# A change to a kernel

A Trainium2 kernel in Tile. Each change is traced through the code before it is run; then its result is given, and at the end why.

## The reference

~~~python
import numpy as np
import jax
import jax.numpy as jnp
def _softmax(x, axis=-1):
    return jax.nn.softmax(x, axis=axis)
def _gelu(x):
    return jax.nn.gelu(x, approximate=True)
def _silu(x):
    return jax.nn.silu(x)
def _sigmoid(x):
    return jax.nn.sigmoid(x)
def _layernorm(x, axis=-1, eps=1e-5):
    m = jnp.mean(x, axis=axis, keepdims=True)
    v = jnp.var(x, axis=axis, keepdims=True)
    return (x - m) / jnp.sqrt(v + eps)
def _scatter_add(tgt, idx, src, axis=0):
    return tgt.at[idx].add(src)
def _segment_sum(src, seg, n):
    return jax.ops.segment_sum(src, seg, n)
kernel_name = 'mk_conv_preact_d2_conv_nchw48_bc757a'
def setup_inputs(seed: int = 0):
    np.random.seed(seed)
    _w = jnp.asarray
    def _rec_inputs():
        import jax
        import jax.numpy as jnp
        _gk = jax.random.key(seed)
        x = -0.0004039 + 1 * jax.random.normal(jax.random.fold_in(_gk, 1), (32, 48, 64, 128), jnp.float32)
        return x
    x = _rec_inputs()
    def _L0_conv_setup():
        import jax, jax.numpy as jnp
        import numpy as np
        B, C, H, W = (32, 48, 64, 128)
        K = 5
        def _conv1d(x, w, b):
            y = jax.lax.conv_general_dilated(x, w, window_strides=(1,), padding=[(2, 2)], dimension_numbers=('NCH', 'OIH', 'NCH'))
            return y + b[None, :, None]
        key = jax.random.key(seed)
        ks = jax.random.split(key, 7)
        s = 0.02
        return {'x': jax.random.normal(ks[0], (B, C, H, W), dtype=jnp.float32), 'down_w': jax.random.normal(ks[1], (C, C, K), dtype=jnp.float32) * s, 'down_b': jax.random.normal(ks[2], (C,), dtype=jnp.float32) * s, 'right_w': jax.random.normal(ks[3], (C, C, K), dtype=jnp.float32) * s, 'right_b': jax.random.normal(ks[4], (C,), dtype=jnp.float32) * s, 'left_w': jax.random.normal(ks[5], (C, C, K), dtype=jnp.float32) * s, 'left_b': jax.random.normal(ks[6], (C,), dtype=jnp.float32) * s}
    _L0_conv_all = _L0_conv_setup()
    _L0_conv_in = {k: v for k, v in _L0_conv_all.items() if k in ('down_w', 'down_b', 'right_w', 'right_b', 'left_w', 'left_b', )}
    del _L0_conv_all
    def _L1_conv_setup():
        import jax, jax.numpy as jnp
        import numpy as np
        B, C, H, W = (32, 48, 64, 128)
        K = 5
        def _conv1d(x, w, b):
            y = jax.lax.conv_general_dilated(x, w, window_strides=(1,), padding=[(2, 2)], dimension_numbers=('NCH', 'OIH', 'NCH'))
            return y + b[None, :, None]
        key = jax.random.key(seed)
        ks = jax.random.split(key, 7)
        s = 0.02
        return {'x': jax.random.normal(ks[0], (B, C, H, W), dtype=jnp.float32), 'down_w': jax.random.normal(ks[1], (C, C, K), dtype=jnp.float32) * s, 'down_b': jax.random.normal(ks[2], (C,), dtype=jnp.float32) * s, 'right_w': jax.random.normal(ks[3], (C, C, K), dtype=jnp.float32) * s, 'right_b': jax.random.normal(ks[4], (C,), dtype=jnp.float32) * s, 'left_w': jax.random.normal(ks[5], (C, C, K), dtype=jnp.float32) * s, 'left_b': jax.random.normal(ks[6], (C,), dtype=jnp.float32) * s}
    _L1_conv_all = _L1_conv_setup()
    _L1_conv_in = {k: v for k, v in _L1_conv_all.items() if k in ('down_w', 'down_b', 'right_w', 'right_b', 'left_w', 'left_b', )}
    del _L1_conv_all
    return {
        "x": x,
        "L0_conv_down_w": _L0_conv_in["down_w"],
        "L0_conv_down_b": _L0_conv_in["down_b"],
        "L0_conv_right_w": _L0_conv_in["right_w"],
        "L0_conv_right_b": _L0_conv_in["right_b"],
        "L0_conv_left_w": _L0_conv_in["left_w"],
        "L0_conv_left_b": _L0_conv_in["left_b"],
        "L1_conv_down_w": _L1_conv_in["down_w"],
        "L1_conv_down_b": _L1_conv_in["down_b"],
        "L1_conv_right_w": _L1_conv_in["right_w"],
        "L1_conv_right_b": _L1_conv_in["right_b"],
        "L1_conv_left_w": _L1_conv_in["left_w"],
        "L1_conv_left_b": _L1_conv_in["left_b"],
    }
def reference(x, L0_conv_down_w, L0_conv_down_b, L0_conv_right_w, L0_conv_right_b, L0_conv_left_w, L0_conv_left_b, L1_conv_down_w, L1_conv_down_b, L1_conv_right_w, L1_conv_right_b, L1_conv_left_w, L1_conv_left_b):
    import jax
    import jax.numpy as jnp
    def _L0_conv_ref(x, down_w, down_b, right_w, right_b, left_w, left_b):
        import jax, jax.numpy as jnp
        import numpy as np
        B, C, H, W = (32, 48, 64, 128)
        K = 5
        def _conv1d(x, w, b):
            y = jax.lax.conv_general_dilated(x, w, window_strides=(1,), padding=[(2, 2)], dimension_numbers=('NCH', 'OIH', 'NCH'))
            return y + b[None, :, None]
        Bb, Cc, Hh, Ww = x.shape
        def step(w, b):
            def f(carry, inp):
                nxt = inp + _conv1d(carry, w, b)
                return (nxt, nxt)
            return f
        xs = jnp.moveaxis(x, 2, 0)
        d0 = xs[0]
        _, d_rest = jax.lax.scan(step(down_w, down_b), d0, xs[1:])
        D = jnp.concatenate([d0[None], d_rest], 0)
        seq = jnp.concatenate([D[Hh - 3::-1], D[Hh - 1:Hh]], 0)
        u0 = D[Hh - 1]
        _, u_rest = jax.lax.scan(step(down_w, down_b), u0, seq)
        U = jnp.concatenate([u0[None], u_rest], 0)[::-1]
        ws = jnp.moveaxis(jnp.moveaxis(U, 0, 2), 3, 0)
        r0 = ws[0]
        _, r_rest = jax.lax.scan(step(right_w, right_b), r0, ws[1:])
        R = jnp.concatenate([r0[None], r_rest], 0)
        l0 = R[Ww - 1]
        _, l_rest = jax.lax.scan(step(left_w, left_b), l0, R[Ww - 2::-1])
        L = jnp.concatenate([l0[None], l_rest], 0)[::-1]
        return jnp.moveaxis(L, 0, 3)
    def _L1_conv_ref(x, down_w, down_b, right_w, right_b, left_w, left_b):
        import jax, jax.numpy as jnp
        import numpy as np
        B, C, H, W = (32, 48, 64, 128)
        K = 5
        def _conv1d(x, w, b):
            y = jax.lax.conv_general_dilated(x, w, window_strides=(1,), padding=[(2, 2)], dimension_numbers=('NCH', 'OIH', 'NCH'))
            return y + b[None, :, None]
        Bb, Cc, Hh, Ww = x.shape
        def step(w, b):
            def f(carry, inp):
                nxt = inp + _conv1d(carry, w, b)
                return (nxt, nxt)
            return f
        xs = jnp.moveaxis(x, 2, 0)
        d0 = xs[0]
        _, d_rest = jax.lax.scan(step(down_w, down_b), d0, xs[1:])
        D = jnp.concatenate([d0[None], d_rest], 0)
        seq = jnp.concatenate([D[Hh - 3::-1], D[Hh - 1:Hh]], 0)
        u0 = D[Hh - 1]
        _, u_rest = jax.lax.scan(step(down_w, down_b), u0, seq)
        U = jnp.concatenate([u0[None], u_rest], 0)[::-1]
        ws = jnp.moveaxis(jnp.moveaxis(U, 0, 2), 3, 0)
        r0 = ws[0]
        _, r_rest = jax.lax.scan(step(right_w, right_b), r0, ws[1:])
        R = jnp.concatenate([r0[None], r_rest], 0)
        l0 = R[Ww - 1]
        _, l_rest = jax.lax.scan(step(left_w, left_b), l0, R[Ww - 2::-1])
        L = jnp.concatenate([l0[None], l_rest], 0)[::-1]
        return jnp.moveaxis(L, 0, 3)
    def _gn(v, G=16, eps=1e-5):
        B_, C_, H_, W_ = v.shape
        g = v.reshape(B_, G, C_ // G, H_, W_)
        m = jnp.mean(g, axis=(2, 3, 4), keepdims=True)
        s = jnp.var(g, axis=(2, 3, 4), keepdims=True)
        return ((g - m) / jnp.sqrt(s + eps)).reshape(v.shape)
    def _ln_c(v, eps=1e-6):
        m = jnp.mean(v, axis=1, keepdims=True)
        s = jnp.var(v, axis=1, keepdims=True)
        return (v - m) / jnp.sqrt(s + eps)
    def _ln_t(v, eps=1e-5):
        m = jnp.mean(v, axis=-1, keepdims=True)
        s = jnp.var(v, axis=-1, keepdims=True)
        return (v - m) / jnp.sqrt(s + eps)
    def _to_tokens(v):
        B_, C_, H_, W_ = v.shape
        return v.reshape(B_, C_, H_ * W_).transpose(0, 2, 1)
    def _from_tokens(t, like):
        B_, C_, H_, W_ = like.shape
        return t.transpose(0, 2, 1).reshape(B_, C_, H_, W_)
    x = x + _L0_conv_ref(_gn(x), L0_conv_down_w, L0_conv_down_b, L0_conv_right_w, L0_conv_right_b, L0_conv_left_w, L0_conv_left_b)
    x = x + _L1_conv_ref(_gn(x), L1_conv_down_w, L1_conv_down_b, L1_conv_right_w, L1_conv_right_b, L1_conv_left_w, L1_conv_left_b)
    return x
~~~

## The kernel

This version passes the check below. Parts that the changes do not touch are left out, as marked.

~~~python
from contextlib import ExitStack
import concourse.bass as bass
import concourse.tile as tile
from concourse import mybir
from concourse._compat import with_exitstack
F32 = mybir.dt.float32
AF = mybir.ActivationFunctionType
ALU = mybir.AluOpType
C = 48
ODD = 64
P = ODD + C
TAPS = 5
GROUPS = 16
GN_EPS = 1e-5
SIDES = (slice(0, C), slice(ODD, ODD + C))
GB = 8
E8 = 8
FULL = 128
NG = E8 * C // FULL
NQ = 4
LOAD = 16
DOWN, RIGHT, LEFT = range(3)
PIECES = (
# ... lines 24 to 34 left out
PRODUCTS = (
# ... lines 36 to 45 left out
PHASES = (
# ... lines 47 to 60 left out
def kernel_body(
    ctx: ExitStack,
    tc: tile.TileContext,
    x: bass.AP,
    w: bass.AP,
# ... lines 66 to 68 left out
):
    nc = tc.nc
    B, _, H, W = x.shape
    NK = W // E8
    NH = H // E8
    KQ = NK // NQ
    WQ = W // NQ
    N = NK * GB
    RUN = KQ * GB
    LINE = E8 * RUN
    UNIT = NH * LINE
    SLOT = 2 * NG * UNIT
    HALF = H // 2
    NGRP = B // GB
    BN = 512
    NBN = H * W // (2 * BN)
    CHANNEL = H * W * GB
    PAD = 1024
    assert N == FULL and SLOT == NG * HALF * N and SLOT == 6 * UNIT
    cpool = ctx.enter_context(tc.tile_pool(name="cpool", bufs=1))
    stat_pool = ctx.enter_context(tc.tile_pool(name="stat", bufs=1))
    dram = ctx.enter_context(tc.tile_pool(name="dram", bufs=1, space=bass.MemoryType.DRAM))
    ps_step = ctx.enter_context(
        tc.tile_pool(name="ps_step", bufs=1, space=bass.MemoryType.PSUM)
    )
    ps_rows = ctx.enter_context(
        tc.tile_pool(name="ps_rows", bufs=1, space=bass.MemoryType.PSUM)
    )
    ps_stat = ctx.enter_context(
        tc.tile_pool(name="ps_stat", bufs=1, space=bass.MemoryType.PSUM)
    )
    def const(shape, name):
        return cpool.tile(shape, F32, tag=name, name=name)
    arena = const([FULL, 3 * SLOT + 4 * UNIT], "arena")
    slot = [arena[:, i * SLOT : (i + 1) * SLOT] for i in range(3)]
    stage = arena[:, 3 * SLOT :].rearrange("p (i n) -> p i n", i=4)
    wt = {k: const([FULL, NG, NG * FULL], f"w{k}") for k in ("right", "left")}
    downs = const([FULL, 2, NG, NG * FULL], "downs")
    wt |= {f"down{i}": downs[:, i] for i in range(2)}
    bd = const([FULL, NG, 2, 3], "bd")
    mask_sb = const([P, P], "mask_sb")
    maskp = const([P, NG, FULL], "maskp")
    mask_in = const([FULL, NG, P], "mask_in")
    last = const([FULL, NG * N], "last")
    junk = const([FULL, BN], "junk")
    def kept(name):
        return [
            dram.tile([C, CHANNEL + PAD], F32, tag=f"{name}{g}", name=f"{name}{g}")[:, 0:CHANNEL]
            for g in range(NGRP)
        ]
    source = [kept("xin"), kept("mid")]
    ups = [kept("upa"), kept("upb")]
    taps = [
        [dram.tile([C, TAPS, C], F32, tag=f"taps{i}{j}", name=f"taps{i}{j}") for j in range(3)]
        for i in range(2)
    ]
    spill = [
        dram.tile([2 * NG, FULL, UNIT], F32, tag=f"spill{i}", name=f"spill{i}")
        for i in range(4)
    ]
    HELD = (2, 1, 0)
    held = {
        j: dram.tile([C, 2 * CHANNEL // NQ], F32, tag=f"held{j}", name=f"held{j}") for j in HELD
    }
    def by_row(t, e, h0, h1):
        t = t.rearrange("c (i q a e n) -> e a c i q n", i=E8, q=NQ, a=NH, e=E8)[e, h0 // E8]
        return t[:, h0 % E8 : h0 % E8 + h1 - h0].rearrange("c i q n -> c (i q) n")
    def lines(t, h0, h1):
        t = t.rearrange("c (i q a n) -> a c i q n", i=E8, q=NQ, a=NH)[h0 // E8]
        return t[:, h0 % E8 : h0 % E8 + h1 - h0].rearrange("c i q n -> c (i q) n")
    def by_col(t, e, j):
        return t.rearrange("c (i q n) -> i q c n", i=E8, q=NQ)[e, j]
    def dma(dst, src, queue=None):
        (queue or nc.sync).dma_start(dst, src)
    tail = {}
    def in_order(fn, *args):
        traced = nc.cur_bb.bb.instructions
        n = len(traced)
        fn(*args)
        for ins in traced[n:]:
            if ins.engine in tail:
                tc.add_manual_dep(
                    ins,
                    tail[ins.engine].name,
                    mybir.DependencyInfo(
                        mybir.DependencyClass.NoSync, mybir.DependencyReason.DATA
                    ),
                    reason="in_order",
                )
            tail[ins.engine] = ins
    def pieces(o):
        return [(e, c0, c1, p0) for e, c0, c1, g, p0 in PIECES if g == o]
    coeffs = {}
    def slots(k):
        return (0, 1, 2) if k % 2 == 0 else (2, 1, 0)
    def load_weights(key: str, layer: int, way: int, dma=dma):
        t = taps[layer][way]
        for j in range(TAPS):
            d, si = divmod(TAPS - 1 - j, 2)
            dma(t[:, j], w[SIDES[si], layer, way, d, SIDES[0]])
        nc.gpsimd.memset(wt[key], 0.0)
        for e, c0, c1, i, p0 in PIECES:
            to = C * (e - TAPS // 2) - FULL * (i - 1)
            dma(
                wt[key][p0 : p0 + c1 - c0, i, to : to + TAPS * C],
                t[c0:c1].rearrange("c k m -> c (k m)"),
            )
    def load_constants(dma):
        dma(mask_sb, mask)
        for e, c0, c1, o, p0 in PIECES:
            dma(bd[p0 : p0 + c1 - c0, o], bias[c0:c1])
            dma(mask_in[p0 : p0 + c1 - c0, o], mask[c0:c1])
    def spread_masks():
        for e, c0, c1, o, p0 in PIECES:
            nc.gpsimd.tensor_copy(maskp[:, o, p0 : p0 + c1 - c0], mask_sb[:, c0:c1])
        nc.gpsimd.tensor_scalar(mask_in, mask_in, 2.0 / E8, None, ALU.mult)
    def stat_tile(shape, name, key):
        return stat_pool.tile(shape, F32, tag=name, name=f"{name}_{key}")
    def scaling(key, layer, g, averages, masks):
        n = len(masks)
        yield from averages(key)
        mean_p, var_p = averages.result
        def average(ps, rhs):
            for i in range(n):
                nc.tensor.matmul(ps, masks[i], rhs[:, i], start=i == 0, stop=i == n - 1)
        def expand(ps, rhs):
            for o in range(NG):
                nc.tensor.matmul(ps[:, o], maskp[:, o], rhs, start=True, stop=True)
        def small(name):
            return stat_tile([FULL, NG, GB], name, key)
        ps = ps_stat.tile([FULL, 2 * NG + 2, GB], F32, tag="ps_stat", name=f"ps_{key}")
        average(ps[0:P, 0], mean_p)
        yield
        mean_c = stat_tile([P, GB], "mean_c", key)
        nc.vector.tensor_copy(mean_c, ps[0:P, 0])
        yield
        expand(ps[:, 1 : 1 + NG], mean_c)
        yield
        mean = small("mean")
        nc.vector.tensor_copy(mean, ps[:, 1 : 1 + NG])
        at = mean if n > 1 else mean_c.unsqueeze(1)
        np_ = FULL if n > 1 else P
        spare = small("dev")
        dev = spare[0:np_, 0:n]
        nc.vector.tensor_tensor(dev, mean_p, at, ALU.subtract)
        nc.vector.tensor_tensor(dev, dev, dev, ALU.mult)
        nc.vector.tensor_tensor(dev, dev, var_p, ALU.add)
        yield
        average(ps[0:P, 1 + NG], dev)
        yield
        var_c = stat_tile([P, GB], "var_c", key)
        nc.vector.tensor_copy(var_c, ps[0:P, 1 + NG])
        yield
        expand(ps[:, 2 + NG :], var_c)
        yield
        var = small("var")
        nc.vector.tensor_scalar(var, ps[:, 2 + NG :], GN_EPS, None, ALU.add)
        std = small("std")
        nc.scalar.activation(std, var, AF.Sqrt)
        yield
        yield
        r0 = std
        nc.vector.reciprocal(r0, std)
        t0 = spare
        nc.vector.tensor_tensor(t0, var, r0, ALU.mult)
        nc.vector.tensor_tensor(t0, t0, r0, ALU.mult)
        yield
        nc.vector.tensor_scalar(t0, t0, -0.5, 1.5, ALU.mult, ALU.add)
        scale, offset = (
            stat_pool.tile(
                [FULL, NG, GB], F32, tag=f"{t}{layer}{g}", name=f"{t}{layer}{g}"
            )
            for t in ("scale", "offset")
        )
        nc.vector.tensor_tensor(scale, r0, t0, ALU.mult)
        nc.vector.scalar_tensor_tensor(offset, mean, -1.0, scale, ALU.mult, ALU.mult)
        coeffs[layer, g] = scale, offset
    class InputStats:
        def __init__(self, key, nv):
            self.nv = nv
            if nv:
                self.st = stat_tile([P, nv, NBN * 6], "bn", key)
            if nv < GB:
                self.sum, self.neg, self.dev2 = (
                    stat_tile([P, GB, NBN], f"{n}_x", key)[:, nv:] for n in ("sum", "neg", "dev2")
                )
        def take(self, i, nat, b):
            for n in range(nat.shape[-1] // BN):
                at = slice(6 * (i + n), 6 * (i + n + 1))
                nc.vector.bn_stats(self.st[:, b, at], nat[:, b, n * BN : (n + 1) * BN])
# ... lines 259 to 310 left out
        def __init__(self, key):
            self.st = stat_tile([FULL, NG * GB, NQ * 6], "bn", key)
        def take(self, j, g, nat, b):
            view = nat.rearrange("p (n b) -> p b n", b=GB)
            nc.vector.bn_stats(self.st[:, g * GB + b, 6 * j : 6 * (j + 1)], view[:, b])
        def __call__(self, key):
            mv = stat_tile([FULL, NG, GB, 2], "mv_r", key)
            for g in range(NG):
                for b in range(GB):
                    nc.vector.bn_aggr(mv[:, g, b], self.st[:, g * GB + b])
                yield
            self.result = mv[:, :, :, 0], mv[:, :, :, 1]
    class ResultStatsA:
        def __init__(self, key):
            self.sum, self.neg, self.dev2 = (
                stat_tile([FULL, NG * GB, NQ], n, key) for n in ("sum", "neg", "dev2")
            )
# ... lines 328 to 346 left out
        def __call__(self, key):
# ... lines 348 to 353 left out
            nc.vector.tensor_tensor(
                dev, dev, mean.unsqueeze(2).to_broadcast([FULL, NG * GB, NQ]), ALU.add
            )
            nc.vector.tensor_tensor(dev, dev, dev, ALU.mult)
            yield
            nc.vector.scalar_tensor_tensor(
                dev, self.dev2, 1.0 / n, dev, ALU.mult, ALU.add
            )
            var = stat_tile([FULL, NG * GB], "var_r", key)
            nc.vector.tensor_reduce(var, dev, mybir.AxisListType.X, ALU.add)
            nc.vector.tensor_scalar(var, var, 1.0 / NQ, None, ALU.mult)
            yield
            self.result = tuple(t.rearrange("p (g b) -> p g b", g=NG) for t in (mean, var))
    x_masks = [mask_sb]
    r_masks = [mask_in[:, g] for g in range(NG)]
    def take_in(g, h0, nat):
        n = nat.shape[-1] // W
        for s in range(2):
            h = h0 + s * n
            if n < E8:
                dma(
                    nat[SIDES[s]],
                    x[g * GB : (g + 1) * GB, :, h : h + n].rearrange("b c h w -> c b (h w)"),
                )
            else:
                for b in range(GB):
                    take_batch(g, b, h, s, nat)
    def take_batch(g, b, h, s, nat):
        n = nat.shape[-1] // W
        dma(nat[SIDES[s], b], x[g * GB + b, :, h : h + n].rearrange("c h w -> c (h w)"))
    def permute(nat, r0, perm, engines):
        rows = perm.shape[-1] // (W * GB)
        src = nat.rearrange("p b (r q k e) -> p r q e k b", q=NQ, k=KQ, e=E8)
        dst = perm.rearrange("p (r q e k b) -> p r q e k b", r=rows, q=NQ, e=E8, b=GB)
        for i in range(rows * NQ):
            r, q = divmod(i, NQ)
            eng = engines[i * len(engines) // (rows * NQ)]
            copy = eng.copy if eng is nc.scalar else eng.tensor_copy
            copy(dst[:, r, q], src[:, r0 + r, q])
    def put_out(g, h, perm, stride):
        n = perm.shape[-1] // (W * GB)
        for s in range(2):
            dma(
                lines(source[0][g], h + s * stride, h + s * stride + n),
                perm[SIDES[s]].rearrange("p (m n) -> p m n", n=LINE),
            )
    def row_views(k):
        return [slot[i].rearrange("p (o h n) -> p o h n", o=NG, h=HALF) for i in slots(k)]
    def row(k, h):
        return row_views(k)[h // HALF][:, :, h % HALF]
    def move_rows(k, h0, h1, to_dram):
        _, layer, g = PHASES[k]
        view = row_views(k)[h0 // HALF]
        t = (ups if to_dram else source)[layer][g]
        for h in range(h0, h1, E8):
            end = min(h1, h + E8)
            for o in range(NG):
                for e, c0, c1, p0 in pieces(o):
                    here = view[p0 : p0 + c1 - c0, o, h % HALF : h % HALF + end - h]
                    here = here.rearrange("p h (q n) -> p (h q) n", q=NQ)
                    there = by_row(t, e, h, end)[c0:c1]
                    if to_dram:
                        dma(there, here)
                    else:
                        dma(here, there)
    def scale_rows(k, h0, h1):
        _, layer, g = PHASES[k]
        scale, offset = coeffs[layer, g]
        view = row_views(k)[h0 // HALF][:, :, h0 % HALF : h0 % HALF + h1 - h0]
        view = view.rearrange("p o h (k b) -> p o b h k", b=GB)
        for b in range(GB):
            for o in range(NG):
                args = view[:, o, b], scale[:, o, b : b + 1], offset[:, o, b : b + 1]
                nc.scalar.activation(
                    args[0], args[0], AF.Identity, bias=args[2], scale=args[1]
                )
    def scale_at_once(k, h0, h1, eng):
        _, layer, g = PHASES[k]
        view = row_views(k)[h0 // HALF][:, :, h0 % HALF : h0 % HALF + h1 - h0]
        view = view.rearrange("p o h (k b) -> p o (h k) b", b=GB)
        for t, op in zip(coeffs[layer, g], (ALU.mult, ALU.add)):
            t = t.unsqueeze(2).to_broadcast([FULL, NG, (h1 - h0) * NK, GB])
            eng.tensor_tensor(view, view, t, op)
    UNITS = [(g, half) for g in range(NG) for half in range(2)]
    def quarter(k, j):
        return slot[slots(k)[j % 3]].rearrange("p (o s n) -> p s o n", s=2, o=NG)
    def load_unit(k, j, i, a0=0, a1=NH, e0=0, e1=E8, queue=None):
        _, layer, pair = PHASES[k]
        o, half = UNITS[i]
        part = slice(a0 * LINE, a1 * LINE)
        for e, c0, c1, p0 in pieces(o):
            if not e0 <= e < e1:
                continue
            dma(
                quarter(k, j)[p0 : p0 + c1 - c0, half, o, part],
                by_col(ups[layer][2 * pair + half], e, j)[c0:c1, part],
                queue,
            )
    def spill_unit(k, i, back):
        _, layer, pair = PHASES[k]
        o, half = UNITS[i]
        here, there = quarter(k, 0)[:, half, o], spill[2 * layer + pair][i]
        if back:
            dma(here, there)
        else:
            dma(there, here)
    HH = NH // 2
    def load_residual(k, j, i, nat):
        _, layer, pair = PHASES[k]
        if layer == 0:
            o, half = UNITS[i]
            t = source[0][2 * pair + half]
            for e, c0, c1, p0 in pieces(o):
                dma(nat[p0 : p0 + c1 - c0], by_col(t, e, j)[c0:c1])
            return
        o, r = divmod(i, 2)
        view = nat.rearrange("p (s n) -> p s n", s=2)
        part = slice(r * HH * LINE, (r + 1) * HH * LINE)
        for e, c0, c1, p0 in pieces(o):
            for s in range(2):
                dma(
                    view[p0 : p0 + c1 - c0, s],
                    by_col(source[1][2 * pair + s], e, j)[c0:c1, part],
                    nc.scalar,
                )
    def add_residual(k, j, i, nat):
        o, half = UNITS[i]
        unit = quarter(k, j)[:, half, o]
        nc.gpsimd.tensor_tensor(unit, unit, nat, ALU.add)
    def keep_result(k, j, i):
        _, layer, pair = PHASES[k]
        o, half = UNITS[i]
        for e, c0, c1, p0 in pieces(o):
            dma(
                by_col(source[1][2 * pair + half], e, j)[c0:c1],
                quarter(k, j)[p0 : p0 + c1 - c0, half, o],
            )
    def add_permuted(k, j, i, nat, perm, engines):
        o, r = divmod(i, 2)
        res = quarter(k, j)[:, :, o].rearrange(
            "p s (a e k b) -> p a s b k e", a=NH, e=E8, b=GB
        )[:, r * HH : (r + 1) * HH]
        inp = nat.rearrange("p (s a e k b) -> p a s b k e", s=2, a=HH, e=E8, b=GB)
        dst = perm.rearrange("p (a s b k e) -> p a s b k e", a=HH, s=2, b=GB, e=E8)
        for a in range(HH):
            for s in range(2):
                engines[(2 * a + s) % len(engines)].tensor_tensor(
                    dst[:, a, s], res[:, a, s], inp[:, a, s], ALU.add
                )
    def store_result(k, j, i, perm):
        pair = PHASES[k][2]
        o, r = divmod(i, 2)
        both = out[2 * pair * GB : 2 * (pair + 1) * GB]
        dst = both.rearrange("b c (a e) w -> e a c b w", e=E8)[..., j * WQ : (j + 1) * WQ]
        src = perm.rearrange("p (a b n) -> p a b n", a=HH, b=2 * GB)
        for a in range(HH):
            for e, c0, c1, p0 in pieces(o):
                to = nc.sync if a < HH // 2 else nc.scalar
                dma(dst[e, r * HH + a, c0:c1], src[p0 : p0 + c1 - c0, a], to)
    def hold_result(j, i, perm):
        o, r = divmod(i, 2)
        n = 2 * GB * WQ
        dst = held[j].rearrange("c (a e n) -> e c a n", e=E8, n=n)[:, :, r * HH : (r + 1) * HH]
        for e, c0, c1, p0 in pieces(o):
            dma(dst[e, c0:c1], perm[p0 : p0 + c1 - c0].rearrange("p (a n) -> p a n", n=n))
    def let_result(j, b, part):
        src = held[j][part].rearrange("c (h b n) -> b (c h) n", b=2 * GB, n=WQ)
        dst = out[b, part].rearrange("c h w -> (c h) w")
        dma(dst[:, j * WQ : (j + 1) * WQ], src[b])
    def step(key, weights, b_at, src, inp, dst, whole, part):
        ps = [
            ps_step.tile([FULL, N], F32, tag=f"step{o}", name=f"step{o}_{key}")
            for o in range(NG)
        ]
        left = [sum(1 for p in PRODUCTS if p[1] == o) for o in range(NG)]
        seen = [0] * NG
        for i, o, s in PRODUCTS:
            seen[o] += 1
            nc.tensor.matmul(
                part(whole(ps[o]), -s),
                weights[:, i, FULL * (o - NG * s - i + 1) : FULL * (o - NG * s - i + 2)],
                part(src(i), s),
                start=seen[o] == 1,
                stop=seen[o] == left[o],
            )
            if seen[o] == left[o]:
                layer, way = b_at
                nc.vector.scalar_tensor_tensor(
                    dst(o),
                    whole(ps[o]),
                    bd[:, o, layer, way : way + 1],
                    inp(o),
                    ALU.add,
                    ALU.add,
                )
    def row_step(k, h, prev, inp, name):
        _, layer, g = PHASES[k]
        def part(t, s):
            return t[:, max(0, s) * GB : N + min(0, s) * GB]
        step(
            f"{layer}{g}{name}{h}",
            wt[f"down{layer}"],
            (layer, DOWN),
            lambda i: prev[:, i],
            lambda o: inp[:, o],
            lambda o: row(k, h)[:, o],
            lambda ps: ps,
            part,
        )
    def col_step(k, way, v0, v1):
        _, layer, pair = PHASES[k]
        def col(v):
            kb, e = divmod(v, E8)
            j, kk = divmod(kb, KQ)
            view = slot[slots(k)[j % 3]].rearrange(
                "p (o m e k b) -> p o e k m b", o=NG, e=E8, k=KQ, b=GB
            )
            return lambda o: view[:, o, e, kk]
        def part(t, s):
            t = t.rearrange("p (s a) b -> p s a b", s=2)
            return t[:, :, max(0, s) : NH + min(0, s)] if s else t
        step(
            f"{layer}{pair}{'drl'[way]}{v1}",
            wt["right" if way == RIGHT else "left"],
            (layer, way),
            col(v0),
            col(v1),
            col(v1),
            lambda ps: ps.rearrange("p (m b) -> p m b", b=GB),
            part,
        )
    def scans(k):
        if PHASES[k][0] == "rows":
            for h in range(1, H):
                yield lambda h=h: row_step(k, h, row(k, h - 1), row(k, h), "d")
            end = last.rearrange("p (o n) -> p o n", o=NG)
            for h in range(H - 2, -1, -1):
                yield lambda h=h: row_step(
                    k, h, row(k, h + 1), row(k, h - 1) if h else end, "u"
                )
        else:
# ... lines 595 to 599 left out
    def at(t, fn, *args):
        agenda.append((t, len(agenda), fn, args))
    def spread(t, gen, every):
        def go(t):
            if next(gen, "end") != "end":
                at(t + every, go, t + every)
                agenda.sort(key=lambda a: a[:2])
        at(t, go, t)
    def plan_input(g, times, work, lag, nats, perms):
        stats = InputStats(f"x{g}", GB // 2 if g == 1 else 0)
        rows = nats[0].shape[-1] // W
        ahead, pieces_of = len(nats), rows * W // BN
        per = rows * W * GB // perms[0].shape[-1]
        for j, t in enumerate(times):
            nat = nats[j % ahead]
            if j == 0 and g > 1:
                at(t - 7, take_in, g, 0, nat)
            for i in range(per):
                perm, r = perms[i % len(perms)], i * rows // per
                at(t + i * work / per, permute, nat, r, perm, [nc.gpsimd])
                at(t + i * work / per + 4, put_out, g, 2 * rows * j + r, perm, rows)
            for b in range(stats.nv):
                at(t + lag + 1.25 * b, stats.take, pieces_of * j, nat, b)
            at(t + lag, stats.take_others, pieces_of * j, nat)
            if j + ahead < len(times):
                free = t + max(work, lag + 1.25 * stats.nv, 7)
                at(free, take_in, g, 2 * rows * (j + ahead), nat)
        spread(t + work + lag + (0, 0, 8, 5)[g], scaling(f"x{g}", 0, g, stats, x_masks), 1)
    def plan_rows(k, t0, prev):
# ... lines 629 to 642 left out
        for h0, h1 in zip(cuts, cuts[1:]):
            t = t0 + 2 * (H - 1) - h0
            if k == 0:
                t += 24 if h0 >= HALF else 40
            elif not following:
                t = t0 + 92 + 5 * (H - h1) / E8 + (34 if h1 <= HALF else 0)
            at(t, move_rows, k, h0, h1, True)
        at(
            t0 + H - 1,
            nc.gpsimd.tensor_copy,
            last.rearrange("p (o n) -> p o n", o=NG),
            row(k, H - 1),
        )
    def follows(k):
        _, layer, pair = PHASES[k]
        return PHASES[k - 1] == ("rows", layer, 2 * pair + 1)
    def plan_cols(k, t0, prev):
        _, layer, pair = PHASES[k]
        n = 2 * NG
        after = prev == "cols"
        for i in range(n):
            if follows(k) and UNITS[i][1] == 1:
                other = nc.scalar
                at(t0 - 31 + i, load_unit, k, 0, i, 4, NH, 0, E8, other)
                at(t0 - 13 + i, load_unit, k, 0, i, 2, 4, 0, E8, other)
                at(t0 - 6 + i / n, load_unit, k, 0, i, 1, 2, 0, E8, other)
# ... lines 669 to 677 left out
            at(t0 + 50 + 2 * i, load_unit, k, 3, i)
        final = k == len(PHASES) - 1
        left = t0 + W - 1
        end = left + W - 1
        for i in range(n):
            at(left + 64 + 2 * i, spill_unit, k, i, True)
        units = []
        for n_done, j in enumerate((3, 2, 1, 0)):
            every = 4.5
            if j == 0 and PHASES[k + 1 if not final else k][0] == "rows":
                every = 7
            units += [(left + 34 + 32 * n_done + every * i, j, i) for i in range(n)]
        stats = None
        if layer == 0:
            stats = ResultStatsV(f"r{2 * pair}"), ResultStatsA(f"r{2 * pair + 1}")
        tiles = [stage[:, i] for i in range(4)]
        nats, perms = (tiles, None) if layer == 0 else (tiles[0:2], tiles[2:4])
        if layer:
            nats.append(downs.rearrange("p i g n -> p (i g n)")[:, 0:UNIT])
        ahead = len(nats)
        for u, (t, j, i) in enumerate(units):
            nat = nats[u % ahead]
            o, half = UNITS[i]
            if u < ahead:
                at(left + 16, load_residual, k, j, i, nat)
            elif not (final and j == 0):
                at(units[u - ahead][0] + (3 if layer == 0 else 4.9), load_residual, k, j, i, nat)
            if layer == 0:
                at(t, add_residual, k, j, i, nat)
                at(t + 4, keep_result, k, j, i)
                unit = quarter(k, j)[:, half, o]
                if half == 0:
                    for b in range(GB):
                        at(t + 5 + b, stats[0].take, j, o, unit, b)
                else:
                    at(t + 1, stats[1].take, j, o, unit)
            elif not (final and j == 0):
                perm = perms[u % 2]
                at(t, add_permuted, k, j, i, nat, perm, [nc.gpsimd])
                if final or j not in held:
                    at(t + 5, store_result, k, j, i, perm)
                else:
                    at(t + 5, hold_result, j, i, perm)
        if layer == 0:
            t = units[-1][0] + 14
            g = 2 * pair
            spread(t, scaling(f"r{g}", 1, g, stats[0], r_masks), 1)
            spread(t + 20, scaling(f"r{g + 1}", 1, g + 1, stats[1], r_masks), 1)
        if layer and not final:
            for n in range(len(HELD) * 4 * GB):
                n_done, i = divmod(n, 4 * GB)
                part = slice(i % 2 * C // 2, (i % 2 + 1) * C // 2)
                at(end + 63 + 0.95 * n, let_result, HELD[n_done], i // 2, part)
        if final:
            at(left + 97, last_loads, k)
            at(end + 4, last_results, k)
    def last_tiles(k):
        s = slot[slots(k)[2]].rearrange("p (i n) -> p i n", i=2 * NG)
        return [s[:, i] for i in range(2 * NG)]
    def last_loads(k):
        for i, nat in enumerate(last_tiles(k)):
            load_residual(k, 0, i, nat)
    def last_results(k):
        for i, nat in enumerate(last_tiles(k)):
            o, r = divmod(i, 2)
            part = slice(r * HH * LINE, (r + 1) * HH * LINE)
            unit = quarter(k, 0)[:, :, o, part]
            nat = nat.rearrange("p (s n) -> p s n", s=2)
            nc.vector.tensor_tensor(unit, unit, nat, ALU.add)
            src = unit.rearrange("p s (a e k b) -> p a s b k e", a=HH, e=E8, b=GB)
            perm = stage[:, i % 4]
            dst = perm.rearrange("p (a s b k e) -> p a s b k e", a=HH, s=2, b=GB, e=E8)
            for a in range(HH):
                for s in range(2):
                    eng = (nc.scalar, nc.gpsimd, nc.vector)[(2 * a + s) % 8 % 3]
                    copy = eng.copy if eng is nc.scalar else eng.tensor_copy
                    copy(dst[:, a, s], src[:, a, s])
            store_result(k, 0, i, perm)
    starts = [0]
    for kind, *_ in PHASES:
        starts.append(starts[-1] + 2 * ((H if kind == "rows" else W) - 1))
    for k, (kind, layer, _) in enumerate(PHASES):
        (plan_rows if kind == "rows" else plan_cols)(k, starts[k], PHASES[k - 1][0])
    def wide_nat(i0, n):
        return arena[0:P, i0 : i0 + GB * n * W].rearrange("p (b m) -> p b m", b=GB)
    tiles = [stage[0:P, i] for i in range(4)]
    nats1 = [wide_nat(2 * SLOT + i * UNIT * 4, 8) for i in range(2)]
    plan_input(1, [starts[0] + 38 + 13 * j for j in range(4)], 11, 5, nats1, tiles[2:4])
    nats = [wide_nat(3 * SLOT, 4)]
    times = [starts[2] + 16 + 13.5 * j for j in range(8)]
    plan_input(2, times, 6, 6, nats, tiles[2:4])
    times = [t + 15 * j for t in (starts[3] + 42, starts[4] + 24) for j in range(4)]
    plan_input(3, times, 6, 7, nats, tiles[2:4])
    def more_weights(key, layer, way):
        load_weights(key, layer, way)
    at(starts[1] + 20, more_weights, "right", 0, RIGHT)
    at(starts[1] + 24, more_weights, "left", 0, LEFT)
    at(starts[3] + 10, more_weights, "down1", 1, DOWN)
    at(starts[7] + 50, more_weights, "right", 1, RIGHT)
    at(starts[7] + 54, more_weights, "left", 1, LEFT)
    def first_group():
        later = []
        def hold(dst, src):
            later.append((dst, src))
        def let_go(n):
            for _ in range(min(n, len(later))):
                dma(*later.pop(0))
        spare = {k: wt[k].rearrange("p i n -> p (i n)") for k in ("down1", "right", "left")}
        to_row = [spare["right"][0:C, i * FULL : (i + 1) * FULL] for i in range(9)]
        to_row += [spare["left"][0:C, 0:FULL]]
        one = last[0:C, 0 : C + 1]
        ident = dram.tile([C, C + 1], F32, tag="ident", name="ident")
        square = ident.rearrange("c n -> (c n)")[0 : C * C].rearrange("(c n) -> c n", n=C)
        def make_ident():
            nc.vector.memset(one, 0.0)
            nc.vector.memset(spare["right"], 0.0)
            nc.vector.memset(spare["left"], 0.0)
            dma(ident, one)
            nc.vector.memset(one[:, 0:1], 1.0)
            dma(ident[:, 0:1], one[:, 0:1])
            for m, (e, c0, c1, o, p0) in zip(to_row, PIECES):
                hold(m[c0:c1, p0 : p0 + c1 - c0], square[c0:c1, c0:c1])
        rows = HALF // 2
        parts = [wide_nat(SLOT + i * 2 * HALF * N * 2, rows) for i in range(2)]
        for b in range(2 * GB):
            i, b = divmod(b, GB)
            (nc.vector if b % 2 else nc.gpsimd).memset(parts[i][32:64, b], 0.0)
        def take(i, b):
            for s in range(2):
                take_batch(0, b, i * HALF + s * rows, s, parts[i])
        stats = InputStats("x0", GB)
        perms = [spare["down1"][0:P, 0 : W * GB]]
        perms += [row_views(0)[0][0:P, o, 24:32].rearrange("p h n -> p (h n)") for o in range(NG)]
        more = [spare[k][0:P, 0 : W * GB] for k in ("down1", "right", "left")]
        more += [slot[2][0:P, i * W * GB : (i + 1) * W * GB] for i in range(4)]
        def permute_row(i, r, *engines):
            ring = more if i else perms
            permute(parts[i], r, ring[r % len(ring)], engines)
        def put_row(i, r):
            ring = more if i else perms
            put_out(0, i * HALF + r, ring[r % len(ring)], rows)
        def rows_by_product(h0, n):
            src = parts[0][0:C].rearrange("p b (r k e) -> p e r k b", k=NK, e=E8)
            for o in range(NG):
                ps = ps_rows.tile([FULL, n * N], F32, tag=f"rows{o}", name=f"rows{o}_{h0}")
                mine = [(e, m) for m, (e, _, _, g, _) in zip(to_row, PIECES) if g == o]
                for i, (e, m) in enumerate(mine):
                    nc.tensor.matmul(
                        ps.rearrange("p (r k b) -> p r k b", r=n, b=GB),
                        m,
                        src[:, e, h0 : h0 + n],
                        start=i == 0,
                        stop=i == len(mine) - 1,
                    )
                nc.scalar.copy(
                    row_views(0)[0][:, o, h0 : h0 + n],
                    ps.rearrange("p (r n) -> p r n", n=N),
# ... lines 835 to 848 left out
        for r in range(8, 12):
            permute_row(0, r, nc.gpsimd, nc.scalar)
        for r in range(8, 12):
            put_row(0, r)
# ... lines 853 to 897 left out
    def catch_up(t):
        while agenda and agenda[0][0] <= t:
            _, _, fn, args = agenda.pop(0)
            in_order(fn, *args)
# ... lines 902 to 907 left out
_WAYS = ("down", "right", "left")
# ... lines 909 to 911 left out
    for layer in range(2):
# ... lines 913 to 923 left out
def _group_mask(np):
    group = np.full(P, -1)
    for s in SIDES:
        group[s] = np.arange(C) // (C // GROUPS)
    same = (group[:, None] == group[None, :]) & (group[:, None] >= 0)
    return np.where(same, np.float32(GROUPS / (2 * C)), np.float32(0))
def kernel(**inputs):
# ... lines 931 to 937 left out
    args = [
        nc.dram_tensor(name, a.shape, mybir.dt.from_np(a.dtype), kind="ExternalInput").ap()
        for name, a in arrays.items()
    ]
    args.append(nc.dram_tensor("out_0", x.shape, F32, kind="ExternalOutput").ap())
# ... lines 943 to 947 left out
~~~

## The check

Each version is built for the chip and then run in the instruction-level simulator with its race detector on. The run must end, and the outputs must be finite and agree with the reference within bounds. A version can fail by a data race, a semaphore race, a deadlock, NaN or inf, wrong values, a read of memory that it has not written, or a refusal by the build. The simulator fills memory that was never written with NaN and refuses most reads of bytes that still belong to an earlier tile. Tile gives a tile its slot at its first write; tiles of one tag take their slots in the order in which the code first writes them, while other ready work may be reordered; a deadlock over slots is found when the kernel is built.

## Change 1, to the kernel above

~~~diff
--- before.py
+++ after.py
@@ -128,7 +128,9 @@
     ]
     HELD = (2, 1, 0)
     held = {
-        j: dram.tile([C, 2 * CHANNEL // NQ], F32, tag=f"held{j}", name=f"held{j}") for j in HELD
+        (j, half): dram.tile([NG, FULL, UNIT], F32, tag=f"held{j}{half}", name=f"held{j}{half}")
+        for j in HELD
+        for half in range(2)
     }
     def by_row(t, e, h0, h1):
         t = t.rearrange("c (i q a e n) -> e a c i q n", i=E8, q=NQ, a=NH, e=E8)[e, h0 // E8]
@@ -457,25 +459,12 @@
             dma(here, there)
         else:
             dma(there, here)
-    HH = NH // 2
     def load_residual(k, j, i, nat):
         _, layer, pair = PHASES[k]
-        if layer == 0:
-            o, half = UNITS[i]
-            t = source[0][2 * pair + half]
-            for e, c0, c1, p0 in pieces(o):
-                dma(nat[p0 : p0 + c1 - c0], by_col(t, e, j)[c0:c1])
-            return
-        o, r = divmod(i, 2)
-        view = nat.rearrange("p (s n) -> p s n", s=2)
-        part = slice(r * HH * LINE, (r + 1) * HH * LINE)
+        o, half = UNITS[i]
+        t = source[layer][2 * pair + half]
         for e, c0, c1, p0 in pieces(o):
-            for s in range(2):
-                dma(
-                    view[p0 : p0 + c1 - c0, s],
-                    by_col(source[1][2 * pair + s], e, j)[c0:c1, part],
-                    nc.scalar,
-                )
+            dma(nat[p0 : p0 + c1 - c0], by_col(t, e, j)[c0:c1], nc.scalar if layer else None)
     def add_residual(k, j, i, nat):
         o, half = UNITS[i]
         unit = quarter(k, j)[:, half, o]
@@ -488,38 +477,31 @@
                 by_col(source[1][2 * pair + half], e, j)[c0:c1],
                 quarter(k, j)[p0 : p0 + c1 - c0, half, o],
             )
-    def add_permuted(k, j, i, nat, perm, engines):
-        o, r = divmod(i, 2)
-        res = quarter(k, j)[:, :, o].rearrange(
-            "p s (a e k b) -> p a s b k e", a=NH, e=E8, b=GB
-        )[:, r * HH : (r + 1) * HH]
-        inp = nat.rearrange("p (s a e k b) -> p a s b k e", s=2, a=HH, e=E8, b=GB)
-        dst = perm.rearrange("p (a s b k e) -> p a s b k e", a=HH, s=2, b=GB, e=E8)
-        for a in range(HH):
-            for s in range(2):
-                engines[(2 * a + s) % len(engines)].tensor_tensor(
-                    dst[:, a, s], res[:, a, s], inp[:, a, s], ALU.add
-                )
+    def by_image(t):
+        return t.rearrange("p (a e k b) -> p a b k e", a=NH, e=E8, b=GB)
+    def by_w(t):
+        return t.rearrange("p (a b k e) -> p a b k e", a=NH, b=GB, e=E8)
+    def add_permuted(k, j, i, nat, perm):
+        o, half = UNITS[i]
+        res = by_image(quarter(k, j)[:, half, o])
+        for a in range(NH):
+            nc.gpsimd.tensor_tensor(by_w(perm)[:, a], res[:, a], by_image(nat)[:, a], ALU.add)
+    def in_output(j, g, e):
+        t = out[g * GB : (g + 1) * GB].rearrange("b c (a e) w -> e (c a) b w", e=E8)
+        return t[e, :, :, j * WQ : (j + 1) * WQ]
     def store_result(k, j, i, perm):
         pair = PHASES[k][2]
-        o, r = divmod(i, 2)
-        both = out[2 * pair * GB : 2 * (pair + 1) * GB]
-        dst = both.rearrange("b c (a e) w -> e a c b w", e=E8)[..., j * WQ : (j + 1) * WQ]
-        src = perm.rearrange("p (a b n) -> p a b n", a=HH, b=2 * GB)
-        for a in range(HH):
-            for e, c0, c1, p0 in pieces(o):
-                to = nc.sync if a < HH // 2 else nc.scalar
-                dma(dst[e, r * HH + a, c0:c1], src[p0 : p0 + c1 - c0, a], to)
+        o, half = UNITS[i]
+        for e, c0, c1, p0 in pieces(o):
+            dst = in_output(j, 2 * pair + half, e)[c0 * NH : c1 * NH]
+            src = perm[p0 : p0 + c1 - c0].rearrange("p (a b n) -> p a b n", a=NH, b=GB)
+            dma(dst.rearrange("(c a) b n -> c a b n", a=NH), src)
     def hold_result(j, i, perm):
-        o, r = divmod(i, 2)
-        n = 2 * GB * WQ
-        dst = held[j].rearrange("c (a e n) -> e c a n", e=E8, n=n)[:, :, r * HH : (r + 1) * HH]
-        for e, c0, c1, p0 in pieces(o):
-            dma(dst[e, c0:c1], perm[p0 : p0 + c1 - c0].rearrange("p (a n) -> p a n", n=n))
-    def let_result(j, b, part):
-        src = held[j][part].rearrange("c (h b n) -> b (c h) n", b=2 * GB, n=WQ)
-        dst = out[b, part].rearrange("c h w -> (c h) w")
-        dma(dst[:, j * WQ : (j + 1) * WQ], src[b])
+        o, half = UNITS[i]
+        dma(held[j, half][o], perm, nc.scalar)
+    def let_result(j, half, e):
+        src = held[j, half].rearrange("o p (a b n) -> (o p a) b n", a=NH, b=GB)
+        dma(in_output(j, half, e), src[e * C * NH : (e + 1) * C * NH])
     def step(key, weights, b_at, src, inp, dst, whole, part):
         ps = [
             ps_step.tile([FULL, N], F32, tag=f"step{o}", name=f"step{o}_{key}")
@@ -713,7 +695,7 @@
                     at(t + 1, stats[1].take, j, o, unit)
             elif not (final and j == 0):
                 perm = perms[u % 2]
-                at(t, add_permuted, k, j, i, nat, perm, [nc.gpsimd])
+                at(t, add_permuted, k, j, i, nat, perm)
                 if final or j not in held:
                     at(t + 5, store_result, k, j, i, perm)
                 else:
@@ -723,11 +705,12 @@
             g = 2 * pair
             spread(t, scaling(f"r{g}", 1, g, stats[0], r_masks), 1)
             spread(t + 20, scaling(f"r{g + 1}", 1, g + 1, stats[1], r_masks), 1)
+        if layer:
+            at(left + 10, nc.scalar.copy, junk[:, 0:1], quarter(k, 3)[:, 0, 0, RUN - 1 : RUN])
         if layer and not final:
-            for n in range(len(HELD) * 4 * GB):
-                n_done, i = divmod(n, 4 * GB)
-                part = slice(i % 2 * C // 2, (i % 2 + 1) * C // 2)
-                at(end + 63 + 0.95 * n, let_result, HELD[n_done], i // 2, part)
+            todo = [(j, half, e) for j in HELD for half in range(2) for e in range(E8)]
+            for n, what in enumerate(todo):
+                at(end + 63 + 1.9 * n, let_result, *what)
         if final:
             at(left + 97, last_loads, k)
             at(end + 4, last_results, k)
@@ -739,19 +722,14 @@
             load_residual(k, 0, i, nat)
     def last_results(k):
         for i, nat in enumerate(last_tiles(k)):
-            o, r = divmod(i, 2)
-            part = slice(r * HH * LINE, (r + 1) * HH * LINE)
-            unit = quarter(k, 0)[:, :, o, part]
-            nat = nat.rearrange("p (s n) -> p s n", s=2)
+            o, half = UNITS[i]
+            unit = quarter(k, 0)[:, half, o]
             nc.vector.tensor_tensor(unit, unit, nat, ALU.add)
-            src = unit.rearrange("p s (a e k b) -> p a s b k e", a=HH, e=E8, b=GB)
             perm = stage[:, i % 4]
-            dst = perm.rearrange("p (a s b k e) -> p a s b k e", a=HH, s=2, b=GB, e=E8)
-            for a in range(HH):
-                for s in range(2):
-                    eng = (nc.scalar, nc.gpsimd, nc.vector)[(2 * a + s) % 8 % 3]
-                    copy = eng.copy if eng is nc.scalar else eng.tensor_copy
-                    copy(dst[:, a, s], src[:, a, s])
+            for a in range(NH):
+                eng = (nc.scalar, nc.gpsimd, nc.vector)[a % 3]
+                copy = eng.copy if eng is nc.scalar else eng.tensor_copy
+                copy(by_w(perm)[:, a], by_image(unit)[:, a])
             store_result(k, 0, i, perm)
     starts = [0]
     for kind, *_ in PHASES:
~~~

### Trace

1. The hunks in order.
- `held`: three DRAM tiles `[C, 2 * CHANNEL // NQ]` become six, keyed `(j, half)`, each `[NG, FULL, UNIT]`, with tags `held{j}{half}`.
- `load_residual`: both layers now load unit `(o, half)`; layer 1 uses the scalar queue. `HH` is removed.
- `add_permuted`: loops over eight `a`, for one half only, on gpsimd. `by_image`, `by_w` and `in_output` are new.
- `store_result`: one DMA per piece, on sync. `hold_result`: one DMA on scalar. `let_result`: one DMA per `(j, half, e)`.
- `plan_cols`: the engine list is dropped, a scalar copy into `junk[:, 0:1]` is added at `left + 10`, and 48 calls of `let_result` are spaced 1.9 apart.
- `last_results`: per unit `(o, half)`, with eight copies over three engines.

2. Sizes. NK=16, NH=8, KQ=4, WQ=32, N=128, RUN=32, LINE=256, UNIT=8*256=2048, NG=3, SLOT=12288, CHANNEL=65536. An old held tile has 48*32768=1572864 elements. Two new ones have 2*3*128*2048=1572864. The DRAM total is unchanged, and SBUF and PSUM gain no tile.

3. Column layout. `by_col` takes `[e, j]` of `(i q n)`, leaving 65536/(8*4)=2048 elements per channel. `lines` puts row h at a=h//8, i=h%8, so a unit on residue e holds h=8a+e. `permute` orders the inside as `(e k b)` for each row and quarter, with w=32j+8k+e. `by_image` splits 2048 as 8*8*4*8 `(a e k b)` and yields `a b k e`. Flattening `(k e)` gives w-32j, and `by_w` stores exactly that. Both operands of the add go through `by_image`, so they agree element by element.

4. Does residual `nat` match the unit it is added to? For u=0: i=0, o=0, half=0, `source[1][2*pair]`, and the unit is `quarter(k, j)[:, 0, 0]`. For i=3: o=1, half=1, `source[1][2*pair+1]` against `[:, 1, 1]`. For i=5: o=2, half=1. `keep_result` in layer 0 wrote the same `by_col` slices with the same pieces. The ten pieces cover all 128 partitions of each group, as the full-width `add_residual` in layer 0 already needs, so no byte of `nat` is unwritten.

5. Does `let_result` find the right channel and residue at `e * C * NH`? It needs partition 128*o+p to equal 48*e+c. `PIECES` is left out, but `load_weights` places an output at column `C * (e - TAPS // 2) - FULL * (i - 1)` plus 48*tap plus channel, and `step` slices blocks of 128 from it. A step's output is therefore at 48*e+c-128*o, and that output is the next step's input. For e=2, rows 768 to 1151 of the `(o p a)` axis are linear 96 to 143, crossing from group 0 to group 1, which the merged `(o p a)` axis permits. For e=7 the rows are 2688 to 3071, the end of 384*8=3072.

6. Destination. `"b c (a e) w -> e (c a) b w"`: c has stride 8192, a has stride 8*128=1024 with count 8, so c and a merge into 384 steps of 1024. After `t[e, :, :, 32j:32j+32]` the shape is [384, 8, 32], equal to the source slice. The middle stride is one image. h=8a+e holds on both sides. `HELD` and j=3 together cover the width for each half of pair 0, while the final phase stores groups 2 and 3. `in_output(j, half, e)` uses groups 0 and 1, as the old `out[b]` with b below 16 did.

7. Is `store_result` a legal DMA? For piece e=0 the slice `[0:384]` is split to [48, 8, 8, 32]; `perm` gives [48, 8, 8, 32] with partition as dim 0 only, inside a row of 2048. This meets the partition rule of the Trainium skill's DMA page. A run is 128 bytes, and 48*64=3072 runs are far below the 65,535 per engine limit stated there. Four dims are more than earlier DMAs in the printed lines have. The destination merges to three and the source to two. The Trainium skill does not give a dim limit for a plain copy; this remains the open risk of build refusal.

8. `hold_result`: `held[j, half][o]` is [128, 2048], as is `perm`. Both are complete, and the form is that of `spill_unit`. For each j, i=0..5 fills o=0..2 for both halves, so all 3 rows of each tile are written. The calls lie at units t+5, at latest about left+34+96+22.5+5 (or up to left+34+96+35+5 with spacing 7); end is left+127. First let is at end+63=left+190, after left+170. Every read follows its writes in trace order, and Tile makes the semaphore.

9. Buffer reuse in `plan_cols`. Perm 0 is added into at t, stored at t+5, and reused at t+9. `nats` has three entries: the load for u=3 is traced at units[0]+4.9, after the add at units[0], and used at units[0]+13.5. The old unit read both halves of a group for half the lines; the new one reads one half for all lines. After two units the same region has been consumed, so reload at left+64+2i follows the last j=3 add at left+56.5. The loads for a following phase are partly in omitted lines; each unit's last read is never later than before, except that nothing moved past its pair.

10. The new copy: `quarter(k, 3)[:, 0, 0, 31:32]` is [128, 1], a=0, e=0, k=3, b=7, thus column w=120. It lies in slot 0 of the rotation, which holds quarter 3 until left+64. That column is written in the right scan before `left` and rewritten by the left scan a few steps after `left`, so it is never unwritten memory. `junk` is [128, 512] in SBUF, and the scalar engine may write it. The copy delays later scalar work until a vector step already traced, so it points only backwards.

11. Could the extra scalar queue waits form a cycle? `in_order` chains each engine in trace order, and every data wait also targets earlier traced instructions. The hold waits on a gpsimd add traced five units before. Backward edges alone make no cycle. No tile with rotating slots is added.

12. `last_results`: `last_loads` at left+97 fills six tiles of 2048 in the slot of quarter 2, whose last add is at left+66+22.5=left+88.5. `nat` i pairs with `quarter(k, 0)[:, half, o]`, in slot 0, a different slot. For a=0..7 the engines are scalar, gpsimd, vector, and so on, all on SBUF. `stage[:, i % 4]` is rewritten at i=4 and i=5 after its store; Tile tracks that read of `perm`.

13. The remaining names: `HH` has no printed user left; `plan_cols`, `plan_rows` and `scans` are partly left out. `nc.scalar if layer else None` falls to sync through `queue or nc.sync`.

14. Weighing: indices, coverage and ordering close. The riskiest new access is `let_result` reading a held tile across groups, closed by `(o p a)` together with the weight column formula. What stays open is the four-dim shape in `store_result`. The forecast is a pass.

Verdict before the run: it passes the check (chance of passing: 79 in 100).

### Result

The version produced NaN or inf.

~~~text
NonfiniteError: held20_108 has 98304 nan elements, 100%
~~~

## Trying a fix

The message names a `held20` tile, j=2 and half=0, and 98304 elements, all NaN. One `let_result` reads C*NH=384 rows of GB*WQ=256 elements, which is 98304, so the whole slice was never written. Change 1 keyed the dict by `(j, half)`, but `plan_cols` still tests `if final or j not in held:` with the integer j. No integer is a key any more, so the test is true for every unit: `store_result` always runs and `hold_result` never does. The 48 `let_result` calls still run, and `let_result(2, 0, 0)` is traced first. A repair that keeps the `let_result` calls has to send j=2, 1 and 0 of the earlier phase to `hold_result` again. Testing against `HELD` does that and keeps the new tiles; `todo` already iterates over `HELD`. No other printed line tests membership in `held`.

~~~diff
--- before.py
+++ after.py
@@ -697,5 +697,5 @@
                 perm = perms[u % 2]
                 at(t, add_permuted, k, j, i, nat, perm)
-                if final or j not in held:
+                if final or j not in HELD:
                     at(t + 5, store_result, k, j, i, perm)
                 else:
~~~

With `HELD` tested, each j of 2, 1 and 0 writes o=0..2 of both halves, at latest at left+170, before the first `let_result` at left+190. Tile counts and space stay the same. `hold_result` is traced for the first time, yet its [128, 2048] copy has the form of `spill_unit`. The `store_result` shape has already been built. The remaining risk is a wrong value or an ordering fault that the early stop hid; a pass is likely. Chance of passing: 90 in 100.

The patched version passed the check.

The pass confirms the cause: with `HELD` tested, the held tiles are written before `let_result` reads them and the outputs agree, though the patched version was not run on a chip. The patch cures the fault, adds no order and gives up no part of the change. Testing `(j, half) not in held` on the same line would mend it as well, since `half` is in scope there.

## Why change 1 failed

The rule that decides the case is Python's membership test on a dictionary: it compares with the keys, and an integer never equals a tuple. It is seen in the code alone. Before the change the keys of `held` were the integers of `HELD`, which kept the same line right. A chip would be harmed too: `let_result` copies whatever the DRAM tile contains over slices of `out` that `store_result` had filled (not run).

The trace in hindsight. Step 8 went wrong: "For each j, i=0..5 fills o=0..2 for both halves, so all 3 rows of each tile are written." It took for granted that `hold_result` is reached and computed its times, so its later claim that every read follows its writes is false as well. The condition was never evaluated, although it is printed as context in the diff.

Step 1 recorded the new keys but listed no use of `held` outside the helpers. Step 6 leaned on the same premise when it let `HELD` and j=3 share the width; in the failing version all four quarters of the non-final pair go to `store_result`, and the `let_result` calls would then overwrite three of them. Step 11 reasoned about a hold's wait, but no hold exists there. Step 13 checked the removed name `HH` and not the uses of the re-keyed dictionary. Step 14 carried the error on: coverage did not close, and the four-dim shape in `store_result` was not the only thing left open. The layouts in steps 3 and 5 hold, and the times in step 8 are right for the patched version.

To carry over. When a change alters the keys of a dictionary, evaluate every remaining membership test and lookup on it with a real value, unchanged lines included, before crediting the writes behind that branch.
